# A change to a kernel

A Trainium2 kernel in raw Bass for eight cores. Each change is traced through the code before it is run; then its result is given, and at the end why.

## The inputs

From the reference program:

~~~python
kernel_name = 'mk_sandwich_d1_jaxref_2048_a8a6bc'
def setup_inputs(seed: int = 0):
    np.random.seed(seed)
    _w = jnp.asarray
    def _L0_attn_setup():
        import jax, jax.numpy as jnp
        import numpy as np
        HEADS = 16
        key = jax.random.key(seed)
        ks = jax.random.split(key, 5)
        B, T, D = (2, 2048, 2048)
        s = 0.02
        return {'x': jax.random.normal(ks[0], (B, T, D), dtype=jnp.float32), 'Wq': jax.random.normal(ks[1], (D, D), dtype=jnp.float32) * s, 'Wk': jax.random.normal(ks[2], (D, D), dtype=jnp.float32) * s, 'Wv': jax.random.normal(ks[3], (D, D), dtype=jnp.float32) * s, 'Wo': jax.random.normal(ks[4], (D, D), dtype=jnp.float32) * s}
    _L0_attn_in = _L0_attn_setup()
    def _L0_ffn_setup():
        import jax, jax.numpy as jnp
        import numpy as np
        HIDDEN = 2048
        INTER = 5632
        B, S = (2, 2048)
        def _ternary(key, shape):
            return jax.random.randint(key, shape, -1, 2).astype(jnp.float32)
        key = jax.random.key(seed)
        ks = jax.random.split(key, 7)
        x = jax.random.normal(ks[0], (B, S, HIDDEN), dtype=jnp.float32)
        gate_w = _ternary(ks[1], (INTER, HIDDEN))
        up_w = _ternary(ks[2], (INTER, HIDDEN))
        down_w = _ternary(ks[3], (HIDDEN, INTER))
        gate_s = jax.random.uniform(ks[4], (INTER,), minval=0.01, maxval=0.1, dtype=jnp.float32)
        up_s = jax.random.uniform(ks[5], (INTER,), minval=0.01, maxval=0.1, dtype=jnp.float32)
        down_s = jax.random.uniform(ks[6], (HIDDEN,), minval=0.01, maxval=0.1, dtype=jnp.float32)
        return {'x': x, 'gate_w': gate_w, 'up_w': up_w, 'down_w': down_w, 'gate_s': gate_s, 'up_s': up_s, 'down_s': down_s}
    _L0_ffn_in = _L0_ffn_setup()
    _d = {
        "L0_attn_x": _L0_attn_in["x"],
        "L0_attn_Wq": _L0_attn_in["Wq"],
        "L0_attn_Wk": _L0_attn_in["Wk"],
        "L0_attn_Wv": _L0_attn_in["Wv"],
        "L0_attn_Wo": _L0_attn_in["Wo"],
        "L0_ffn_gate_w": _L0_ffn_in["gate_w"],
        "L0_ffn_up_w": _L0_ffn_in["up_w"],
        "L0_ffn_down_w": _L0_ffn_in["down_w"],
        "L0_ffn_gate_s": _L0_ffn_in["gate_s"],
        "L0_ffn_up_s": _L0_ffn_in["up_s"],
        "L0_ffn_down_s": _L0_ffn_in["down_s"],
    }
    _x0 = _d["L0_attn_x"]
    _d["L0_attn_x"] = jax.random.normal(jax.random.fold_in(jax.random.key(seed), 1), (4, 4096, 2048), dtype=_x0.dtype)
    del _x0
    return _d
~~~

## The kernel

This version passes the check below. Parts that the changes do not touch are left out, as marked.

~~~python
import numpy as np
import concourse.bass as bass
import concourse.mybir as mybir
from concourse.bass_utils import run_bass_kernel_spmd
from contextlib import ExitStack
F32 = mybir.dt.float32
BF16 = mybir.dt.bfloat16
AF = mybir.ActivationFunctionType
ALU = mybir.AluOpType
D = 2048
T = 4096
H = 16
ND = 16
NI = 44
NIG = 11
INTER = 5632
INV_SQRT_T = 1.0 / 64.0
EPS = 1e-5
NT = 32
NA = 18
class Side:
    def __init__(self, k):
        self.k = k
        if k == 0:
            self.own = list(range(NA))
            self.order = list(range(NT))
            self.blocks = [(4, 4), (8, 4), (12, 4), (16, 2), (0, 4)]
            self.npe = {4: 1, 8: 2, 12: 2, 16: 2, 0: 0}
            self.cols = False
            self.lag = {4: 2, 8: 2, 12: 1, 16: 0, 0: 2}
            self.ffn = [4, 4, 4, 3, 3]
            self.npt = 6
            self.q_from = 6
            self.q_gap = 1
            self.q_pre = 2
            self.q_cap = 8.0
            self.o_gap = 2
        else:
            self.own = list(range(NA, NT))
            self.order = self.own + list(range(NA))
            self.blocks = [(18, 4), (22, 4), (26, 4), (30, 2)]
            self.npe = {18: 4, 22: 4, 26: 4, 30: 2}
            self.cols = True
            self.lag = {18: 5, 22: 5, 26: 5, 30: 5}
            self.ffn = [4, 4, 3, 3]
            self.npt = 7
            self.q_from = 30
            self.q_gap = 2
            self.q_pre = 1
            self.q_cap = 4.0
            self.o_gap = 0
        self.keys = list(range(self.own[-1] + 1))
        self.tail = [t for t in self.order if t not in self.keys]
        self.n_own = len(self.own)
        self.t_own = 128 * self.n_own
        self.chunks = []
        for own, tiles in ((True, self.own), (False, [t for t in self.keys if t not in self.own])):
            for n in range(0, len(tiles), 4):
                self.chunks.append((own, n, tiles[n], len(tiles[n:n + 4])))
        self.col = {t0: (t0 - self.own[0]) for t0, n in self.blocks}
SIDES = (Side(0), Side(1))
NOUT = 128 * max(sd.n_own for sd in SIDES)
ENGS = ("sync", "tensor", "vector", "scalar", "gpsimd")
DMAQ = ("qc",) + tuple(f"qx{i}" for i in range(3)) + ("qw0", "qw1") \
    + ("qcd", "qs0", "qs1", "qs2", "qs3", "qk0", "qk1", "qv0", "qv1", "qwq0", "qwq1", "qcast") \
    + tuple(f"qwo{i}" for i in range(4)) + tuple(f"qr{i}" for i in range(3)) \
    + tuple(f"qy{i}" for i in range(3)) + ("qzs0", "qzs1", "qz0", "qz1") \
    + tuple(f"qg{i}" for i in range(3)) + tuple(f"qd{i}" for i in range(5)) \
    + ("qyl0", "qyl1", "qds", "qdr0", "qdr1") + tuple(f"qo{i}" for i in range(4)) + tuple(f"qf{i}" for i in range(4))
SEMS = ("pe", "dve", "act", "pool") + DMAQ
class Rec:
    def __init__(self):
        self.items = {e: [] for e in ENGS}
        self.cnt = {s: 0 for s in SEMS}
        self.common = {e: 0 for e in ENGS}
        self.seen = {e: {} for e in ENGS}
    def wait(self, eng, ev):
        if ev is None:
            return
        sem, val = ev
        if val <= 0 or self.seen[eng].get(sem, 0) >= val:
            return
        self.seen[eng][sem] = val
        self.items[eng].append(("w", sem, val))
    def op(self, eng, fn, waits=(), inc=None):
        for ev in waits:
            self.wait(eng, ev)
        amt = 0
        if inc is not None:
            amt = 16 if inc in DMAQ else 1
            self.cnt[inc] += amt
        self.items[eng].append(("o", fn, inc, amt))
        return (inc, self.cnt[inc]) if inc else None
    def mark(self, sem):
        return (sem, self.cnt[sem])
    def split(self):
        self.common = {e: len(self.items[e]) for e in ENGS}
class Ctx:
    pass
def build_nc():
    nc = bass.Bass("TRN2", target_bir_lowering=False)
    dts = {}
    for name, shape, dt, kind in [
        ("x", [T, D], F32, "ExternalInput"),
        ("wq", [H, 128, 16 * 128], F32, "ExternalInput"),
# ... lines 106 to 127 left out
    ]:
        dts[name] = nc.dram_tensor(name, shape, dt, kind=kind)
# ... lines 130 to 132 left out
    def small(name, shape, dt):
        nonlocal off
        n = shape[1] * (4 if dt == F32 else 2)
        t = nc.alloc_sbuf_tensor_at(name, shape, dt, offset=off)
        off += (n + 31) // 32 * 32
        return t
# ... lines 139 to 165 left out
    A = nc.alloc_sbuf_tensor_at
# ... lines 167 to 171 left out
    sh.ps = [nc.alloc_psum_tensor(f"ps{i}", [128, 1024], F32) for i in range(4)]
    progs = []
    for sd in SIDES:
        c = Ctx()
        c.nc, c.d, c.sd, c.r = nc, dts, sd, Rec()
# ... lines 177 to 183 left out
    with ExitStack() as stack:
        for name in SEMS:
            sems[name] = stack.enter_context(nc.semaphore(name))
        with nc.Block() as blk:
            def mk(ename):
                def emit(E, items):
                    for it in items:
                        if it[0] == "w":
                            E.wait_ge(sems[it[1]], it[2])
                        else:
                            inst = it[1](E)
                            if it[2] is not None:
                                inst.then_inc(sems[it[2]], it[3])
                def f(E):
                    n = progs[0].r.common[ename]
                    assert n == progs[1].r.common[ename]
                    emit(E, progs[0].r.items[ename][:n])
                    side = E.value_load(dts["side"].ap())
                    with E.If(side < 1):
                        emit(E, progs[0].r.items[ename][n:])
                    with E.Else():
                        emit(E, progs[1].r.items[ename][n:])
# ... lines 206 to 212 left out
def layout(c, base):
    nc, sd = c.nc, c.sd
    kk = sd.k
    def A(name, shape, dt, offset):
        return nc.alloc_sbuf_tensor_at(f"{name}_{kk}", shape, dt, offset=base + offset)
    K = 1024
    TK = 128 * len(sd.keys)
# ... lines 220 to 260 left out
    c.qh = [A(f"qh{i}", [128, sd.t_own], BF16, offset=o_q + i * 2 * sd.t_own) for i in range(2)]
# ... lines 262 to 284 left out
def bank(c, i):
    return c.ps[i // 2][:, (i % 2) * 512:(i % 2) * 512 + 512]
def dma(c, eng, sem, out_ap, in_ap, waits=()):
    return c.r.op(eng, lambda E: E.dma_start(out_ap, in_ap), waits=waits, inc=sem)
def mm(c, out, lhsT, rhs, start, stop, waits=(), inc=False):
    return c.r.op("tensor", lambda E: E.matmul(out, lhsT, rhs, start=start, stop=stop),
                  waits=waits, inc="pe" if inc else None)
def tp(c, out, in_, waits=(), inc=False):
    return c.r.op("tensor", lambda E: E.transpose(out, in_, c.idn[:]),
                  waits=waits, inc="pe" if inc else None)
def vop(c, name, *args, waits=(), **kw):
    return c.r.op("vector", lambda E: VEC[name](E, *args, **kw), waits=waits, inc="dve")
def sop(c, name, *args, waits=(), **kw):
    return c.r.op("scalar", lambda E: ACT[name](E, *args, **kw), waits=waits, inc="act")
def pop(c, name, *args, waits=(), **kw):
    return c.r.op("gpsimd", lambda E: VEC[name](E, *args, **kw), waits=waits, inc="pool")
VEC = {
    "copy": lambda E, o, i: E.tensor_copy(o, i),
# ... lines 303 to 311 left out
ACT = {
# ... lines 313 to 315 left out
def evac(c, which, out, in_, waits):
    if which == "act":
        return sop(c, "copy", out, in_, waits=waits)
    return vop(c, "copy", out, in_, waits=waits)
def cast_list(c):
    d = c.d
# ... lines 322 to 331 left out
        for hf in range(2):
# ... lines 333 to 337 left out
def next_cast(c, waits):
    if c.casts:
        o, i = c.casts.pop(0)
        c.ev_cast = dma(c, "gpsimd", "qcast", o, i, waits=waits)
def phase_a(c):
    d, r, sd = c.d, c.r, c.sd
# ... lines 344 to 351 left out
    e0 = r.mark("pool")
    pop(c, "memset", c.ebig[:, 31:32], 1.0, waits=[e0])
    ev_const = pop(c, "memset", c.ebig[:, 63:64], 1.0, waits=[e0])
    ev_w = {}
    ev_x = {}
    def load_x(t):
        w = [ev_apply[t - 3]] if t >= 3 else []
        ev_x[t] = dma(c, "sync", f"qx{t % 3}", c.xst[t % 3][:],
                      d["x"].ap()[t * 128:(t + 1) * 128, :], waits=w)
# ... lines 361 to 372 left out
    r.split()
    sop(c, "act", c.lva[1][:], c.eps[:], AF.Ln, waits=[ev_const])
    def stats(t):
        if t >= NT:
# ... lines 377 to 385 left out
        e = vop(c, "agg", c.mva[b][:], c.bna[b][:], waits=[r.mark("dve")])
        e = sop(c, "act", c.lva[b][:], c.mva[b][:, 1:2], AF.Ln, bias=c.eps[:, 0:1],
                waits=[e, ev_const])
        ev_rs[t] = sop(c, "act", c.rsa[b][:], c.lva[b][:], AF.Exp, scale=-0.5, waits=[e])
    stats(0)
    ev_idn = vop(c, "copy", c.idn[:], c.idf[:], waits=[ev_cf])
    ev_ind = vop(c, "copy", c.ind[:], c.indf[:], waits=[ev_cf])
    c.ev_ind = ev_ind
    def apply(t):
# ... lines 395 to 408 left out
    if sd.tail:
        pop(c, "memset", c.xsum[:], 0.0)
        pop(c, "memset", c.nms[:], 0.0)
        ev_zero = pop(c, "memset", c.sbig[:], 0.0)
    def turn(t, hf):
        b = t % 2
        ob = bank(c, 4 + hf).bitcast(BF16)
        for jj in range(8):
            j = hf * 8 + jj
            w = []
            if jj == 0:
                w = [ev_apply[t], ev_idn] + ([ev_xl[(t - 1, hf)]] if t >= 1 else [])
            e = tp(c, ob[:, jj * 128:(jj + 1) * 128], c.xn[b][:, j * 128:(j + 1) * 128],
                   waits=w, inc=(jj == 7))
        ev_tp[t] = e
        dst = c.xown if t < sd.n_own else c.xoth
        tt = t if t < sd.n_own else t - sd.n_own
        ov = dst[:].rearrange("p (j t) -> p j t", j=16)[:, hf * 8:hf * 8 + 8, tt * 128:(tt + 1) * 128]
        ev_xl[(t, hf)] = sop(c, "copy", ov, ob.rearrange("p (j t) -> p j t", j=8), waits=[e])
    ev_pb = [None] * 4
    ev_store = [None] * 4
    ev_vsmm = [None] * 4
    ct = {"tile": 0, "unit": 0}
    c.ev_kv = {}
    pend = []
    skips = [gt + i for own, t0, gt, nt in sd.chunks for i in range(nt) if gt + i > sd.own[0]]
    def flush_vsum():
        while pend:
            pend.pop(0)()
    vbank = [7 if sd.tail else 6, 6, 6, 6]
    def proj_tile(kind, g, cc, i, slot, who):
        own, t0, gt, nt = sd.chunks[cc]
        p0 = t0 if own else sd.n_own + t0
        pb = ct["tile"] % 4
        ct["tile"] += 1
        w512 = c.wres[1 if kind == "k" else 0]
        src, st = (c.xown, sd.t_own) if own else (c.xoth, 128 * NA)
        W = nt * 128
        for j in range(ND):
            w = []
            if j == 0:
                w = [ev_w[f"{kind}{g}"], ev_pb[pb], ev_xl[(p0 + (nt - 1 if kind == "k" else i), 1)]]
            xs = src[:, j * st + t0 * 128:j * st + t0 * 128 + W]
            if kind == "k":
                e = mm(c, bank(c, pb)[:, 0:W], w512[:, j * 512 + i * 128:j * 512 + (i + 1) * 128], xs,
                       start=(j == 0), stop=(j == ND - 1), waits=w, inc=(j == ND - 1))
            else:
                e = mm(c, bank(c, pb), xs[:, i * 128:(i + 1) * 128], w512[:, j * 512:(j + 1) * 512],
                       start=(j == 0), stop=(j == ND - 1), waits=w, inc=(j == ND - 1))
        flush_vsum()
        w = [e, ev_store[slot], ev_vsmm[slot], ev_idn, ev_ind]
        if slot >= 2:
            w.append(ev_apply[max(t for t in range(NT) if t % 3 == 2)])
        if kind == "k":
            ev = evac(c, who, c.stg[slot][:, i * W:(i + 1) * W], bank(c, pb)[:, 0:W], w)
        else:
            sv = c.stg[slot][:, 0:4 * W].rearrange("p (h t) -> p h t", h=4)[:, :, i * 128:(i + 1) * 128]
            ev = evac(c, who, sv, bank(c, pb).rearrange("p (h t) -> p h t", h=4), w)
            u = gt + i
            first, fin = u == skips[0], u == skips[-1] and not sd.tail
            m = 64 if sd.tail else 128
            def vsum(u=u, sv=sv, ev=ev, slot=slot, first=first, fin=fin):
                w = [ev, ev_const] + ([c.ev_vs] if first else [])
                ev_vsmm[slot] = mm(c, bank(c, vbank[g])[0:m, :], c.ebig[:, 31 - u:31 - u + m], sv, start=first,
                                   stop=fin, waits=w, inc=True)
            if u in skips:
                pend.append(vsum)
        ev_pb[pb] = ev
        return ev
    hh = {"n": 0, "idx": 0}
    done_ln = []
    n_step = 2 * n_key + len(sd.tail)
    def pace(idx):
        if not sd.tail:
            return idx + 6
        n = int(1.3 * idx) + 6
        return n if n <= 2 * n_key else 2 * n_key + int(0.6 * (idx - (2 * n_key - 6) / 1.3))
    def ln_steps(upto):
        while hh["n"] < min(upto, n_step):
            n = hh["n"]
            hh["n"] += 1
            if n < 2 * n_key:
                turn_next(n)
            else:
                t = n_key + n - 2 * n_key
                stats(t + 2)
                apply(t + 1)
    def proj_unit(kind, g, cc):
        slot = ct["unit"] % (4 if hh["n"] == n_step else 2)
        ct["unit"] += 1
        own, t0, gt, nt = sd.chunks[cc]
        W = nt * 128
        p0 = t0 if own else sd.n_own + t0
        evs = []
        for i in range(nt if kind == "v" else 4):
            need = 2 * (p0 + (i + 1 if kind == "v" else nt)) if g == 0 else 0
            ln_steps(need if hh["idx"] < 4 else max(need, pace(hh["idx"])))
            hh["idx"] += 1
            who = "act" if i % 2 == 0 else "dve"
            evs.append(proj_tile(kind, g, cc, i, slot, who))
        scr = d["kscr" if kind == "k" else "vscr"].ap()
        ev_store[slot] = dma(
            c, "scalar", f"qs{slot}",
            scr[g * 4:(g + 1) * 4, :, gt * 128:gt * 128 + W].rearrange("h p t -> p h t"),
            c.stg[slot][:, 0:4 * W].rearrange("p (h t) -> p h t", h=4), waits=evs)
        c.ev_kv.setdefault((kind, g), {})[slot] = ev_store[slot]
    def tail_parts():
        ln_steps(n_step)
        e = sop(c, "act", c.xsum[:], c.xsum[:], AF.Identity, bias=c.nms[:, 0:1], waits=[r.mark("dve")])
        e1 = vop(c, "copy", c.xhi[:], c.xsum[:], waits=[e])
        c.ev_xparts = vop(c, "tt", c.xlo[:], c.xsum[:], c.xhi[:], ALU.subtract, waits=[e1])
    def tail_sum():
        o = bank(c, 4)
        for j in range(ND):
            f = slice(j * 128, (j + 1) * 128)
            mm(c, o[:, j:j + 1], c.xhi[:, f], c.onesb[:, 0:1], start=True, stop=False,
               waits=[c.ev_xparts, ev_const, ev_xl[(n_key - 1, 0)]] if j == 0 else ())
            e = mm(c, o[:, j:j + 1], c.xlo[:, f], c.onesb[:, 0:1], start=False, stop=True, inc=True)
        B = c.sbig[:].rearrange("p (k q) -> p q k", q=64)
        e = vop(c, "copy", B[:, NA, 0:16], o[:, 0:16], waits=[e, ev_zero])
        e = vop(c, "tt", B[:, NA, 16:32], o[:, 0:16], B[:, NA, 0:16], ALU.subtract, waits=[e])
        c.ev_lump = vop(c, "copy", B[:, NA + 32, :], B[:, NA, :], waits=[e])
    def lump(g):
        for k in range(32):
            j = k % 16
            mm(c, bank(c, vbank[g])[0:64, :], c.sbig[:, k * 64:(k + 1) * 64],
               c.wres[0][:, j * 512:(j + 1) * 512], start=False, stop=(k == 31),
               waits=[c.ev_lump, ev_w[f"v{g}"]] if k == 0 else (), inc=(k == 31))
    def vsum_out(g):
        flush_vsum()
        if sd.tail:
            lump(g)
        e = r.mark("pe")
        cols = slice(g * 512, (g + 1) * 512)
        ob = bank(c, vbank[g])
        e1 = vop(c, "copy", c.vs[:, cols], ob[0:64, :], waits=[e])
        c.ev_vs = vop(c, "tt", c.vs[32:64, cols], ob[32:64, :], c.vs[32:64, cols],
                      ALU.subtract, waits=[e1])
    c.ev_vs = None
    def turn_next(H_):
        t, hf = H_ // 2, H_ % 2
        if t < 4:
            turn(t, hf)
            if hf == 1:
                stats(t + 1)
                apply(t + 1)
            if H_ == 7:
                stats(5)
            return
        if hf == 0:
            stats(t + 2)
            apply(t + 1)
        turn(t, hf)
    nch = len(sd.chunks)
    for cc in range(nch):
        proj_unit("v", 0, cc)
        if cc < nch - 2:
            proj_unit("k", 0, cc)
    flush_vsum()
    if not sd.tail:
        vsum_out(0)
    for g in range(1, 4):
        ev_w[f"v{g}"] = dma(c, "gpsimd", "qw0", c.wres[0][:], d["wv"].ap()[g], waits=[r.mark("pe")])
        for cc in range(nch - 2 if g == 1 else 0, nch):
            if g > 1 and cc % 2 == 1:
                next_cast(c, [r.mark("pe")])
            proj_unit("k", g - 1, cc)
        ev_w[f"k{g}"] = dma(c, "gpsimd", "qw1", c.wres[1][:], d["wk"].ap()[g], waits=[r.mark("pe")])
        for cc in range(nch):
            if cc % 2 == 1:
                next_cast(c, [r.mark("pe")])
            if sd.tail and g == 1 and cc == nch - 2:
                tail_parts()
            if sd.tail and g == 1 and cc == nch - 1:
                tail_sum()
            proj_unit("v", g, cc)
        vsum_out(g)
        if g == 1:
# ... lines 587 to 590 left out
    if sd.tail:
        ev_w["v0"] = dma(c, "gpsimd", "qw0", c.wres[0][:], d["wv"].ap()[0], waits=[c.ev_v3])
    for cc in range(nch):
        if cc % 2 == 1:
            next_cast(c, [r.mark("pe")])
        if sd.tail and cc == nch - 2:
            vsum_out(0)
        proj_unit("k", 3, cc)
    c.ev_a_pe = r.mark("pe")
    c.ev_stores = list(ev_store)
    c.ev_pb = ev_pb
def block_units(t0, nt, npe):
    W = 128 * nt
# ... lines 604 to 608 left out
    else:
# ... lines 610 to 612 left out
        diag = [(parts, (m + 1) * 256 + 128, (m * 256, 256))]
    nd = len(full) - npe
    units = [(p, 1024, None, False) for p in full[:min(1, nd)]]
    units += [(p, n, m, not full) for p, n, m in diag]
    units += [(p, 1024, None, False) for p in full[1:nd]]
    units += [(p, 1024, None, True) for p in full[max(nd, 0):]]
    return units
def phase_b(c):
    d, r, sd = c.d, c.r, c.sd
    TO = sd.t_own
    TK = 128 * len(sd.keys)
    NPT = sd.npt
    width = [128 * nt for t0, nt in sd.blocks]
    ev_kl, ev_vl, ev_wq = {}, {}, {}
    ev_head_end = {}
    def load_kv(h):
        s = h % 2
        g = h // 4
        w = [e for kind in "kv" for e in c.ev_kv[(kind, g)].values()]
        if h == 0:
            w += c.ev_ln1
        elif h == 1:
            w += [c.ev_v3]
        else:
            w += [ev_head_end[h - 2]]
        ev_kl[h] = dma(c, "sync", f"qk{s}", c.kh[s][:], d["kscr"].ap()[h][:, 0:TK], waits=w)
        ev_vl[h] = dma(c, "sync", f"qv{s}", c.vh[s][:], d["vscr"].ap()[h][:, 0:TK])
    def load_wq(h):
        s = h % 2
        w = [ev_qlast[h - 2]]
        ev_wq[h] = dma(c, "gpsimd", f"qwq{s}", c.wqh[s][:], d["wq"].ap()[h], waits=w)
    ev_qlast = {}
    ev_q = {}
    st = {"qbank": c.ev_vs}
    pend = []
    def q_ops(h):
        s = h % 2
        ops = []
        for n, (t0, nt) in enumerate(sd.blocks):
            q0 = 128 * (t0 - sd.own[0])
            q1 = q0 + 128 * nt
            for j in range(ND):
                def one(n=n, q0=q0, q1=q1, j=j):
                    w = []
                    if j == 0:
                        w = [ev_wq[h], st["qbank"], c.ev_xown]
                    e = mm(c, bank(c, 7)[:, 0:q1 - q0], c.wqh[s][:, j * 128:(j + 1) * 128],
                           c.xown[:, j * TO + q0:j * TO + q1],
                           start=(j == 0), stop=(j == ND - 1), waits=w, inc=(j == ND - 1))
                    if j < ND - 1:
                        return
                    if n == len(sd.blocks) - 1:
                        ev_qlast[h] = e
                        if h + 2 < H:
                            load_wq(h + 2)
                    def take():
                        we = [e] + ([ev_head_end[h - 2]] if h >= 2 else c.ev_stores)
                        st["qbank"] = sop(c, "copy", c.qh[s][:, q0:q1], bank(c, 7)[:, 0:q1 - q0], waits=we)
                        ev_q[(h, n)] = st["qbank"]
                    pend.append(take)
                ops.append((one, nt / 4.0, j == 0, j == ND - 1))
        return ops
    def flush_q():
        while pend:
            pend.pop(0)()
    c.ev_xown = c.ev_ln1[1]
    load_kv(0)
    load_kv(1)
    ev_zbank = c.ev_vs
    if sd.cols:
        for h in range(H):
            e = mm(c, bank(c, 6)[:, h * sd.n_own:(h + 1) * sd.n_own], c.vs[:, h * 128:(h + 1) * 128],
                   c.ind[:, 0:sd.n_own], start=True, stop=True, waits=[c.ev_vs, c.ev_ind], inc=(h == H - 1))
        ev_zbank = vop(c, "copy", c.vskip[:], bank(c, 6)[:, 0:H * sd.n_own], waits=[e] + c.ev_stores)
    ev_wq.update(enumerate(c.ev_wq0))
    fill = q_ops(0)
    for _ in range(sd.q_pre):
        for _ in range(ND):
            fill.pop(0)[0]()
        flush_q()
    blocks = [(h, n) for h in range(H) for n in range(len(sd.blocks))]
    steps = []
    for bi, (h, n) in enumerate(blocks):
        t0, nt = sd.blocks[n]
        us = block_units(t0, nt, sd.npe[t0])
        for k, u in enumerate(us):
            steps.append((bi, h, n, k, u, k == len(us) - 1))
    N = len(steps)
    per_head = N // H
    ev_qk, ev_exp, ev_sel, ev_pvm, ev_zac, ev_zmm = {}, {}, {}, {}, {}, {}
    ev_last_pv, ev_mul, ev_fold, ev_zlo, ev_zbc, ev_rz = {}, {}, {}, {}, {}, {}
    ev_lnread = {}
    nb = len(blocks)
    all_pe = [t0 == 0 for t0, nt in sd.blocks]
    pv_step, pv_at, mul_step = [], {}, {}
    at_sum, at_ln, at_mul = {}, {}, {}
    for s, (bi, h, n, k, u, last) in enumerate(steps):
        p = max(s + 2, pv_step[-1] if s else 0)
        if k == 0 and bi >= 2:
            p = max(p, mul_step[bi - 2] + sd.o_gap)
        if len(pv_at.get(p, ())) == 2:
            p += 1
        pv_step.append(p)
        pv_at.setdefault(p, []).append(s)
        assert s < NPT or pv_step[s - NPT] <= s
        if last:
            late = sd.lag[sd.blocks[n][0]]
            if not all_pe[n]:
                at_sum.setdefault(p + late, []).append(bi)
            at_ln.setdefault(p + 1 + late, []).append(bi)
            at_mul.setdefault(p + 2 + late, []).append(bi)
            mul_step[bi] = p + 2 + late
    def S(s):
        return c.ps[s % 2]
    def by_pe(s):
        return steps[s][4][3]
    def qk(s):
        bi, h, n, k, u, last = steps[s]
        K, Q = c.kh[h % 2], c.qh[h % 2]
        o = S(s)
        q0 = 128 * (sd.blocks[n][0] - sd.own[0])
        w = [ev_kl[h], ev_q[(h, n)]]
        w += [ev_exp[s - 2]] if s >= 2 else c.ev_pb
        for m, (kt, c0, pc, pw) in enumerate(u[0]):
            ev_qk[s] = mm(c, o[:, pc:pc + pw], K[:, kt * 128:(kt + 1) * 128],
                          Q[:, q0 + c0:q0 + c0 + pw], start=True, stop=True,
                          waits=w if m == 0 else (), inc=(m == len(u[0]) - 1))
    def exp(s):
        bi, h, n, k, u, last = steps[s]
        P, o = c.pt[s % NPT], S(s)
        w = [ev_qk[s]]
        if s >= NPT:
            w += [ev_pvm[s - NPT], ev_zac.get(s - NPT), ev_zmm.get(s - NPT)]
        else:
            w += [c.ev_a_pe, c.ev_vs]
        ev_exp[s] = sop(c, "act", P[:, 0:u[1]], o[:, 0:u[1]], AF.Exp, scale=INV_SQRT_T, waits=w)
        ev_sel[s] = ev_exp[s]
        if u[2]:
            a, st_ = u[2]
            v = P[:, a:a + 2 * st_].rearrange("p (a b) -> p a b", a=2)[:, :, 0:128]
            ev_sel[s] = pop(c, "causal", v, [[0, 2], [1, 128]], c.one, waits=[ev_exp[s]])
    def skipped(n):
        t0, nt = sd.blocks[n]
        return c.ind[:, sd.col[t0]:sd.col[t0] + nt].unsqueeze(2).to_broadcast([64, nt, 128])
    def pv(s):
        bi, h, n, k, u, last = steps[s]
        V, P = c.vh[h % 2], c.pt[s % NPT]
        W = width[n]
        o = bank(c, 4 + bi % 2)
        w = []
        if k == 0:
            w = [ev_mul[bi - 2]] if bi >= 2 else [c.ev_ln1[1]]
            if not sd.cols:
                mm(c, o[:, 0:W], c.vs[:, h * 128:(h + 1) * 128], skipped(n),
                   start=True, stop=False, waits=w + [c.ev_vs, c.ev_ind])
        for m, (kt, c0, pc, pw) in enumerate(u[0]):
            fin = m == len(u[0]) - 1
            ev_pvm[s] = mm(c, o[:, c0:c0 + pw], V[:, kt * 128:(kt + 1) * 128], P[:, pc:pc + pw],
                           start=(sd.cols and k == 0 and m == 0), stop=(last and fin),
                           waits=w + [ev_sel[s], ev_vl[h]] if m == 0 else (), inc=fin)
        if last:
            ev_last_pv[bi] = ev_pvm[s]
            if n == len(sd.blocks) - 1:
                ev_head_end[h] = ev_pvm[s]
    z_open = {}
    def zmm(s):
        bi, h, n, k, u, last = steps[s]
        P = c.pt[s % NPT]
        W = width[n]
# ... lines 782 to 794 left out
    def zcols(bi, us):
        W = width[blocks[bi][1]]
        parts = [(s, p[2]) for s in us for p in steps[s][4][0]]
        assert len(parts) % 4 == 0
        for i, (s, pc) in enumerate(parts):
            j = i % 4
            ev_zmm[s] = r.op("tensor", lambda E, j=j, s=s, pc=pc, i=i: E.matmul(
                bank(c, 6)[32 * j:32 * j + 32, 0:W], c.ones32[:], c.pt[s % NPT][:, pc:pc + W],
                start=(i < 4), stop=(i >= len(parts) - 4), tile_position=(0, 32 * j)),
                waits=[ev_sel[s], ev_lnread[bi - 1] if bi >= 1 else ev_zbank],
                inc="pe" if i == len(parts) - 1 or parts[i + 1][0] != s else None)
    def zbc(bi):
        W = width[blocks[bi][1]]
        zb = bank(c, 6)[:, 0:W]
        mm(c, zb, c.onesb[:], c.zhi[:, 0:W], start=sd.cols, stop=False, waits=[ev_zlo[bi]])
        ev_zbc[bi] = mm(c, zb, c.onesb[:], c.zlo[:, 0:W], start=False, stop=True, inc=True)
    def zacc(s):
        bi, h, n, k, u, last = steps[s]
        P, Z = c.pt[s % NPT], c.zad
        W = width[n]
        e = [ev_sel[s], r.mark("dve")]
        if k == 0:
            cn = c.cnt[:, n * 8:(n + 1) * 8].unsqueeze(2).to_broadcast([128, 8, 128])
            ev_zac[s] = vop(c, "tt", Z[:].rearrange("p (a b) -> p a b", a=8), cn,
                            P[:].rearrange("p (a b) -> p a b", a=8), ALU.add, waits=e + [c.ev_c])
            return
        runs = []
        for m, (kt, c0, pc, pw) in enumerate(u[0]):
            z0 = m * W + c0
            if runs and runs[-1][0] + runs[-1][2] == z0 and runs[-1][1] + runs[-1][2] == pc:
                runs[-1][2] += pw
            else:
                runs.append([z0, pc, pw])
        for z0, pc, pw in runs:
            ev_zac[s] = vop(c, "tt", Z[:, z0:z0 + pw], Z[:, z0:z0 + pw], P[:, pc:pc + pw], ALU.add,
                            waits=e)
    def combine(bi):
        Z = c.zad
        W = width[blocks[bi][1]]
        half = 512
        while half >= W:
            o = c.zr if sd.cols and half == W else Z
            w = [r.mark("dve")]
            ev_fold[bi] = vop(c, "tt", o[:, 0:half], Z[:, 0:half], Z[:, half:2 * half], ALU.add, waits=w)
            half //= 2
    def split(bi):
        W = width[blocks[bi][1]]
        Z, e = c.zad, ev_fold[bi]
        if sd.cols:
            Z = c.zr
            u = end_unit[bi]
            e = vop(c, "tt", Z[:, 0:W], Z[:, 0:W], bank(c, 6)[:, 0:W], ALU.add, waits=[e, ev_zmm[u]])
        w = [e] + [ev_zbc[b] for b in (bi - 1, bi - 2) if b in ev_zbc]
        e = vop(c, "copy", c.zhi[:, 0:W], Z[:, 0:W], waits=w)
        ev_zlo[bi] = vop(c, "tt", c.zlo[:, 0:W], Z[:, 0:W], c.zhi[:, 0:W], ALU.subtract, waits=[e])
    def lnexp(bi):
        W = width[blocks[bi][1]]
        w = [ev_zbc[bi]] + ([ev_mul[bi - 1]] if bi >= 1 else [])
        ev_lnread[bi] = sop(c, "act", c.rz[:, 0:W], bank(c, 6)[:, 0:W], AF.Ln, waits=w)
        ev_rz[bi] = sop(c, "act", c.rz[:, 0:W], c.rz[:, 0:W], AF.Exp, scale=-1.0, waits=[ev_lnread[bi]])
    def mul(bi):
        h, n = blocks[bi]
        W = width[n]
        a0 = h * TO + 128 * (sd.blocks[n][0] - sd.own[0])
        if sd.cols:
            for t in range(sd.blocks[n][1]):
                x = h * sd.n_own + sd.blocks[n][0] - sd.own[0] + t
                q = slice(t * 128, (t + 1) * 128)
                ev_mul[bi] = vop(c, "stt", c.aall[:, a0 + t * 128:a0 + (t + 1) * 128],
                                 bank(c, 4 + bi % 2)[:, q], c.vskip[:, x:x + 1], c.rz[:, q], ALU.add, ALU.mult,
                                 waits=[ev_rz[bi], ev_last_pv[bi], c.ev_a_pe, ev_zbank])
            return
        ev_mul[bi] = vop(c, "tt", c.aall[:, a0:a0 + W], bank(c, 4 + bi % 2)[:, 0:W], c.rz[:, 0:W],
                         ALU.mult, waits=[ev_rz[bi], ev_last_pv[bi], c.ev_a_pe])
    z_at = {}
    for s in range(N):
        if all_pe[steps[s][2]]:
            z_at.setdefault(pv_step[s] + 2, []).append(s)
    def passes(s):
        return sum(p[3] for p in steps[s][4][0]) / 512.0
    share = 0.25 if sd.cols else 1.0
    end_unit = {steps[s][0]: s for s in range(N)}
    mean = (sum(2 * passes(s) + (share * passes(s) if by_pe(s) else 0) for s in range(per_head))
            + ND * sum(nt for t0, nt in sd.blocks) / 4.0) / per_head
    first_step = {}
    for s in range(N):
        first_step.setdefault((steps[s][1], steps[s][2]), s)
    fs = {"credit": 0.0, "next": (0, sd.q_pre), "free": 0}
    def pop_fill(s):
        f, cost, first, last = fill.pop(0)
        f()
        if last:
            fs["free"] = s + sd.q_gap
            h, n = fs["next"]
            fs["next"] = (h, n + 1) if n + 1 < len(sd.blocks) else (h + 1, 0)
        return cost
    for s in range(N + 12):
        if s < N:
            bi, h, n, k, u, last = steps[s]
            if s % per_head == sd.q_from and h + 1 < H:
                fill.extend(q_ops(h + 1))
            if s % per_head == 0 and h >= 1:
                next_cast(c, [r.mark("pe")])
                if sd.k == 0:
                    next_cast(c, [r.mark("pe")])
            qk(s)
        work = passes(s) if s < N else 0
        for p in pv_at.get(s, ()):
            pv(p)
            work += passes(p)
            if by_pe(p) and not all_pe[steps[p][2]]:
                if not sd.cols:
                    zmm(p)
                    work += passes(p)
                elif steps[p][5]:
                    b = steps[p][0]
                    us = [q for q in range(p - 8, p + 1) if q >= 0 and steps[q][0] == b and by_pe(q)]
                    zcols(b, us)
                    work += share * sum(passes(q) for q in us)
        for p in z_at.get(s, ()):
            zmm(p)
            work += passes(p)
        for b in at_sum.get(s, ()):
            zbc(b)
        if s < N and s % per_head == 2 and 1 <= h < H - 1:
            load_kv(h + 1)
        fs["credit"] = min(fs["credit"] + mean - work, sd.q_cap)
        while fill and ((fs["credit"] > 0 and (not fill[0][2] or s >= fs["free"]))
                        or first_step[fs["next"]] <= s + 4):
            fs["credit"] -= pop_fill(s)
            if pend and fill and first_step[fs["next"]] <= s + 4:
                flush_q()
        for b in at_mul.get(s, ()):
            mul(b)
        if s < N:
            exp(s)
        flush_q()
        for b in at_ln.get(s, ()):
            lnexp(b)
        if 1 <= s < N + 1 and not by_pe(s - 1):
            zacc(s - 1)
            if by_pe(s):
                combine(steps[s][0])
                if not sd.cols:
                    split(steps[s][0])
        for p in pv_at.get(s, ()):
            if sd.cols and steps[p][5]:
                split(steps[p][0])
    while c.casts:
        next_cast(c, [])
    c.ev_q_done = ev_qlast[H - 1]
    c.ev_head14 = ev_head_end[H - 2]
    c.ev_b_pe = r.mark("pe")
    c.ev_b_dve = r.mark("dve")
    c.ev_b_act = r.mark("act")
    c.ev_b_pool = r.mark("pool")
    c.ev_mulof = {}
    for i, (t0, nt) in enumerate(sd.blocks):
        for t in range(nt):
            c.ev_mulof[t0 + t - sd.own[0]] = ev_mul[nb - len(sd.blocks) + i]
    c.ev_exp_last = ev_exp[N - 1]
def phase_w(c):
    d, r, sd = c.d, c.r, c.sd
    TO = sd.t_own
    tiles = [t0 + t - sd.own[0] for t0, nt in sd.blocks for t in range(nt)]
    NW = len(tiles)
    c.tiles = tiles
    place = [(b, k) for b, m in enumerate(sd.ffn) for k in range(m)]
    c.first = [place.index((b, 0)) for b in range(len(sd.ffn))]
    ev_wo = []
    for ds in range(4):
# ... lines 966 to 985 left out
    def ring(n, ds):
        return (4 * n + ds + 2) % 6
# ... lines 988 to 1003 left out
    def post(n):
        s2, s3 = n % 2, n % 3
        t = tiles[n]
        X = c.xy[s3]
        for ds in range(4):
            vop(c, "bn", c.bna[s2][:, ds * 6:(ds + 1) * 6], bank(c, ring(n, ds)), waits=[ev_mm[(n, ds)]])
        e = vop(c, "agg", c.mva[s2][:], c.bna[s2][:], waits=[r.mark("dve")])
        e1 = sop(c, "act", c.lva[s2][:], c.mva[s2][:, 1:2], AF.Ln, bias=c.eps[:, 0:1], waits=[e])
        e1 = sop(c, "act", c.rsa[s2][:], c.lva[s2][:], AF.Exp, scale=-0.5, waits=[e1])
        e2 = vop(c, "stt", c.nma[s2][:], c.mva[s2][:, 0:1], -1.0, c.rsa[s2][:], ALU.mult, ALU.mult,
                 waits=[e1])
        e3 = sop(c, "act", X[:], X[:], AF.Identity, bias=c.nma[s2][:, 0:1], waits=[e2, ev_xl[n]])
        for ds in range(4):
            sl = slice(ds * 512, (ds + 1) * 512)
# ... lines 1018 to 1025 left out
        e = vop(c, "agg", c.mvb[s2][:], c.bnb[s2][:], waits=[r.mark("dve")])
        e1 = sop(c, "act", c.lvb[s2][:], c.mvb[s2][:, 1:2], AF.Ln, bias=c.eps[:, 0:1], waits=[e])
        e1 = sop(c, "act", c.rsb[s2][:], c.lvb[s2][:], AF.Exp, scale=-0.5, waits=[e1])
        w = [e1, e] + ([ev_tp[n - 2]] if n >= 2 else [c.ev_q_done])
        ev_z[n] = vop(c, "ts", c.zn[s2][:], X[:], c.mvb[s2][:, 0:1], c.rsb[s2][:, 0:1],
                      ALU.subtract, ALU.mult, waits=w)
    def turn(n):
        s2 = n % 2
        t = tiles[n]
        for hf in range(2):
# ... lines 1036 to 1044 left out
            w = [e, ev_zst.get(n - 2)]
            ev_ev[(n, hf)] = sop(c, "copy", c.zst[s2][:, hf * 1024:(hf + 1) * 1024], ob, waits=w)
        blk, k = place[n]
        ev_zst[n] = dma(c, "scalar", f"qzs{s2}",
# ... lines 1049 to 1075 left out
def phase_c(c):
    d, r, sd = c.d, c.r, c.sd
    NB = len(sd.ffn)
    L = c.NW - 1
# ... lines 1080 to 1082 left out
    def slot_free(i):
        n = max(n for n in range(c.NW) if n % 3 == i)
        return [c.ev_yst[n], c.ev_zw[n], c.ev_w_pe]
    def load_slab(k):
        if k >= len(slabs) or k in ev_slab:
            return
        b, ig, n = slabs[k]
        s = k % 3
        w = [ev_slab_done[k - 3]] if k >= 3 else [c.ev_w_pe]
        ev_slab[k] = dma(c, "sync", f"qg{s}", c.slab[s][:], d[n + "c"].ap()[ig], waits=w)
    def load_dp(k):
        if k >= NB * 44 or k in ev_dp:
            return
        s = k % 5
        if k >= 5:
            w = [ev_dp_done[k - 5]]
        else:
            w = [c.ev_w_pe, c.ev_zst[L - 1], c.ev_zst[L], c.ev_tpw[L]]
        kk = k % 44
        ds, q = kk // 11, kk % 11
        ev_dp[k] = dma(c, "sync", f"qd{s}", c.dp[s][:],
                       d["dwc"].ap()[ds][:, q * 2048:(q + 1) * 2048], waits=w)
    def load_zt(b):
        if b >= NB:
            return
        last = c.first[b] + sd.ffn[b] - 1
        w = [c.ev_zst[last - 1], c.ev_zst[last], c.ev_w_pe]
        if b >= 2:
            w.append(ev_up_done[b - 2])
        if b == 1:
            w += [c.ev_zst[L - 1], c.ev_zst[L], c.ev_tpw[L]]
        n = 2048 * sd.ffn[b]
        c.ev_zt[b] = dma(c, "sync", f"qz{b % 2}", c.zt[b % 2][:, 0:n], d["zscr"].ap()[b][:, 0:n], waits=w)
    all_slots = slot_free(0) + slot_free(1) + slot_free(2)
    ev_up_done = {}
    ev_bank = {b: c.ev_bankw.get(b) for b in range(6)}
    ev_bank[6] = None
    ev_bank[7] = None
    ev_sg = [None] * 4
    ev_h = {}
    ev_hall_free = c.ev_w_pe
    ev_dsb = None
    ev_fst = [None] * 4
    plain = ([0, 1, 2, 3], [4, 5, 6, 7])
    last = [c.ring(L, ds) for ds in range(4)]
    free = [b for b in range(6) if b not in last]
    first_banks = (free + last[:2], last[2:] + [6, 7])
    if sd.k == 0:
        load_zt(0)
# ... lines 1132 to 1135 left out
    ev_ya = {}
    def last_quarter(b, ev_dr, ev_yr):
        W = 128 * sd.ffn[b]
        nt = sd.ffn[b]
        for t in range(nt):
            F = c.fall[:, t * D:(t + 1) * D]
            Y = c.yr[t]
            row = c.tiles[c.first[b] + t]
            for i in range(NI):
                part, off = (0, i * 512) if i < 32 else (1, (i - 32) * 512)
                w = [ev_bank[4 + t]] if i == 0 else []
                if t == 0:
                    w.append(ev_dr[part])
                e = mm(c, bank(c, 4 + t), c.hall[:, i * W + t * 128:i * W + (t + 1) * 128],
                       c.dr[part][:, off:off + 512], start=(i == 0), stop=(i == NI - 1),
                       waits=w, inc=(i == NI - 1))
            ev = vop(c, "tt", F[:, 1536:2048], bank(c, 4 + t), c.dsb[:, 1536:2048], ALU.mult,
                     waits=[e, ev_dsb, ev_fst[t]])
            ev = vop(c, "bn", c.bn4[:, t * 24 + 18:t * 24 + 24], F[:, 1536:2048], waits=[ev])
            mv, lv, rs = c.mv4[:, 2 * t:2 * t + 2], c.lv4[:, t:t + 1], c.rs4[:, t:t + 1]
            ev = vop(c, "agg", mv, c.bn4[:, t * 24:(t + 1) * 24], waits=[ev])
            e1 = sop(c, "act", lv, mv[:, 1:2], AF.Ln, bias=c.eps[:, 0:1], waits=[ev])
            e1 = sop(c, "act", rs, lv, AF.Exp, scale=-0.5, waits=[e1])
            e2 = vop(c, "stt", c.nma[t % 2][:], mv[:, 0:1], -1.0, rs, ALU.mult, ALU.mult, waits=[e1])
            for hf in range(2):
                sl = slice(hf * 1024, (hf + 1) * 1024)
                e3 = sop(c, "act", Y[:, sl], Y[:, sl], AF.Identity, bias=c.nma[t % 2][:, 0:1],
                         waits=[e2, ev_yr[t]])
                e4 = vop(c, "stt", F[:, sl], F[:, sl], rs, Y[:, sl], ALU.mult, ALU.add, waits=[e3])
                ev = dma(c, "sync", f"qf{t}", d["out"].ap()[row * 128:(row + 1) * 128, sl], F[:, sl],
                         waits=[e4])
            ev_out.append(ev)
    for b in range(NB):
        nt = sd.ffn[b]
        W = 128 * nt
        f0 = c.first[b]
        lastb = b == NB - 1
        ev_dr, ev_yr = [None] * 2, [None] * nt
        early = range(0, 4) if b % 2 == 1 else range(8, 11)
        def load_dr(q, ev):
            part, o = (0, q) if q < 8 else (1, q - 8)
            ev_dr[part] = dma(c, "sync", f"qdr{part}", c.dr[part][:, o * 2048:(o + 1) * 2048],
                              d["dwc"].ap()[3][:, q * 2048:(q + 1) * 2048], waits=[ev])
        def load_yr(t):
            ev_yr[t] = dma(c, "sync", f"qf{t}", c.yr[t][:], d["yscr"].ap()[c.tiles[f0 + t]],
                           waits=[ev_up_done[b], c.ev_yst[f0 + t]])
        for ig in range(NIG):
            k = 2 * (b * NIG + ig)
            gb, ub = first_banks if b == 0 and ig == 0 else plain
            for jj in range(4):
                for j in range(ND):
                    w = []
                    if j == 0:
                        w = [c.ev_zt[b], ev_slab[k], ev_bank[gb[jj]]]
                    e = mm(c, bank(c, gb[jj])[:, 0:W], c.slab[k % 3][:, j * 512 + jj * 128:j * 512 + (jj + 1) * 128],
                           c.zt[b % 2][:, j * W:(j + 1) * W],
                           start=(j == 0), stop=(j == ND - 1), waits=w, inc=(j == ND - 1))
                it = ig * 4 + jj
                w = [e, ev_sg[jj]]
                if b == 0 and ig == 0:
                    w += slot_free(2)
                ev_silu[jj] = sop(c, "act", c.sg[jj][:, 0:W], bank(c, gb[jj])[:, 0:W], AF.Silu,
                                  scale=c.gs2[:, it:it + 1], waits=w)
                ev_bank[gb[jj]] = ev_silu[jj]
# ... lines 1200 to 1207 left out
            for jj in range(4):
                for j in range(ND):
                    w = []
                    if j == 0:
                        w = [ev_slab[k + 1], ev_bank[ub[jj]]]
                    e = mm(c, bank(c, ub[jj])[:, 0:W],
                           c.slab[(k + 1) % 3][:, j * 512 + jj * 128:j * 512 + (jj + 1) * 128],
                           c.zt[b % 2][:, j * W:(j + 1) * W],
                           start=(j == 0), stop=(j == ND - 1), waits=w, inc=(j == ND - 1))
                it = ig * 4 + jj
                ev_h[it] = vop(c, "stt", c.hall[:, it * W:(it + 1) * W], bank(c, ub[jj])[:, 0:W],
# ... lines 1219 to 1290 left out
        var = c.mv4[:, 0:2 * nt].rearrange("p (t k) -> p t k", k=2)[:, :, 1:2].rearrange("p t k -> p (t k)")
        e1 = sop(c, "act", c.lv4[:, 0:nt], var, AF.Ln, bias=c.eps[:, 0:1], waits=[em])
        e1 = sop(c, "act", c.rs4[:, 0:nt], c.lv4[:, 0:nt], AF.Exp, scale=-0.5, waits=[e1])
        for t in range(nt):
            F = c.fall[:, t * D:(t + 1) * D]
# ... lines 1296 to 1298 left out
            for hf in range(2):
# ... lines 1300 to 1302 left out
                el = dma(c, "gpsimd", f"qyl{hf}", c.yl[hf][:],
                         d["yscr"].ap()[row][:, hf * 1024:(hf + 1) * 1024], waits=w)
                FF = c.fall[:, t * D + hf * 1024:t * D + (hf + 1) * 1024]
                ev_ya[n] = pop(c, "tt", FF, FF, c.yl[hf][:], ALU.add, waits=[el, ea])
            ev_fst[t] = dma(c, "gpsimd", f"qo{t}", d["out"].ap()[row * 128:(row + 1) * 128, :], F,
                            waits=[ev_ya[n - 1], ev_ya[n]])
    for e in ev_out:
        r.wait("sync", e)
_NC_CACHE = {}
def kernel(L0_attn_x, L0_attn_Wq, L0_attn_Wk, L0_attn_Wv, L0_attn_Wo,
# ... lines 1313 to 1315 left out
    x = np.asarray(L0_attn_x, dtype=f)
    def cols(w, n):
        w = np.asarray(w, dtype=f)
        return np.ascontiguousarray(
            w.reshape(16, 128, -1, n).transpose(2, 1, 0, 3)).reshape(-1, 128, 16 * n)
# ... lines 1321 to 1333 left out
    for sd in SIDES:
        after = np.zeros((32, NA), dtype=f)
# ... lines 1336 to 1338 left out
        for n, (t0, nt) in enumerate(sd.blocks):
            col = after.sum(0)[t0 - sd.own[0]:t0 - sd.own[0] + nt]
            cnt[n] = np.tile(col * nt / 8.0, 8 // nt)
# ... lines 1342 to 1350 left out
        in_maps.append(dict(x=np.ascontiguousarray(x[b][rows]), wq=wq, wk=wk, wv=wv, wo=wo, gw=gw, uw=uw, dw=dw,
                            gs2=gs2, us2=us2, dsb=dsb, ident=ident, ind=tabs[k][0], cnt=tabs[k][1],
                            side=np.array([[k]], dtype=np.int32)))
# ... lines 1354 to 1356 left out
        b, sd = core // 2, SIDES[core % 2]
# ... lines 1358 to 1360 left out
~~~

## The check

Each version is built for the chip and then run in the instruction-level simulator with its race detector on. The run must end, and the outputs must be finite and agree with the reference within bounds. A version can fail by a data race, a semaphore race, a deadlock, NaN or inf, wrong values, a read of memory that it has not written, or a refusal by the build. The simulator fills memory that was never written with NaN and refuses most reads of bytes that still belong to an earlier tile.

## Change 1, to the kernel above

~~~diff
--- before.py
+++ after.py
@@ -41,10 +41,10 @@
             self.blocks = [(18, 4), (22, 4), (26, 4), (30, 2)]
             self.npe = {18: 4, 22: 4, 26: 4, 30: 2}
             self.cols = True
-            self.lag = {18: 5, 22: 5, 26: 5, 30: 5}
+            self.lag = {18: 4, 22: 4, 26: 4, 30: 4}
             self.ffn = [4, 4, 3, 3]
             self.npt = 7
-            self.q_from = 30
+            self.q_from = 24
             self.q_gap = 2
             self.q_pre = 1
             self.q_cap = 4.0
@@ -436,7 +436,7 @@
         while pend:
             pend.pop(0)()
     vbank = [7 if sd.tail else 6, 6, 6, 6]
-    def proj_tile(kind, g, cc, i, slot, who):
+    def proj_tile(kind, g, cc, i, slot, who, amid=None):
         own, t0, gt, nt = sd.chunks[cc]
         p0 = t0 if own else sd.n_own + t0
         pb = ct["tile"] % 4
@@ -446,6 +446,8 @@
         W = nt * 128
         for j in range(ND):
             w = []
+            if j == ND // 2 and amid:
+                amid()
             if j == 0:
                 w = [ev_w[f"{kind}{g}"], ev_pb[pb], ev_xl[(p0 + (nt - 1 if kind == "k" else i), 1)]]
             xs = src[:, j * st + t0 * 128:j * st + t0 * 128 + W]
@@ -503,9 +505,10 @@
         for i in range(nt if kind == "v" else 4):
             need = 2 * (p0 + (i + 1 if kind == "v" else nt)) if g == 0 else 0
             ln_steps(need if hh["idx"] < 4 else max(need, pace(hh["idx"])))
+            amid = (lambda n=need + 2: ln_steps(n)) if hh["idx"] < 3 else None
             hh["idx"] += 1
             who = "act" if i % 2 == 0 else "dve"
-            evs.append(proj_tile(kind, g, cc, i, slot, who))
+            evs.append(proj_tile(kind, g, cc, i, slot, who, amid))
         scr = d["kscr" if kind == "k" else "vscr"].ap()
         ev_store[slot] = dma(
             c, "scalar", f"qs{slot}",
@@ -667,7 +670,8 @@
                             load_wq(h + 2)
                     def take():
                         we = [e] + ([ev_head_end[h - 2]] if h >= 2 else c.ev_stores)
-                        st["qbank"] = sop(c, "copy", c.qh[s][:, q0:q1], bank(c, 7)[:, 0:q1 - q0], waits=we)
+                        cp = pop if sd.cols else sop
+                        st["qbank"] = cp(c, "copy", c.qh[s][:, q0:q1], bank(c, 7)[:, 0:q1 - q0], waits=we)
                         ev_q[(h, n)] = st["qbank"]
                     pend.append(take)
                 ops.append((one, nt / 4.0, j == 0, j == ND - 1))
@@ -879,7 +883,7 @@
     first_step = {}
     for s in range(N):
         first_step.setdefault((steps[s][1], steps[s][2]), s)
-    fs = {"credit": 0.0, "next": (0, sd.q_pre), "free": 0}
+    fs = {"credit": 0.0, "next": (0, sd.q_pre), "free": 0, "pe": 0.0, "act": 0.0, "exp": [0.0, 0.0]}
     def pop_fill(s):
         f, cost, first, last = fill.pop(0)
         f()
@@ -899,6 +903,8 @@
                     next_cast(c, [r.mark("pe")])
             qk(s)
         work = passes(s) if s < N else 0
+        fs["pe"] = max(fs["pe"], fs["exp"][-2] + 0.8) + work
+        scores = fs["pe"]
         for p in pv_at.get(s, ()):
             pv(p)
             work += passes(p)
@@ -918,18 +924,31 @@
             zbc(b)
         if s < N and s % per_head == 2 and 1 <= h < H - 1:
             load_kv(h + 1)
+        fs["pe"] += work - (passes(s) if s < N else 0)
         fs["credit"] = min(fs["credit"] + mean - work, sd.q_cap)
+        while (sd.cols and fill and (not fill[0][2] or s >= fs["free"]) and fs["credit"] > -sd.q_cap
+               and fs["pe"] + 0.5 < fs["exp"][-1] + 0.8):
+            cost = pop_fill(s)
+            fs["credit"] -= cost
+            fs["pe"] += cost
         while fill and ((fs["credit"] > 0 and (not fill[0][2] or s >= fs["free"]))
                         or first_step[fs["next"]] <= s + 4):
-            fs["credit"] -= pop_fill(s)
+            cost = pop_fill(s)
+            fs["credit"] -= cost
+            fs["pe"] += cost
             if pend and fill and first_step[fs["next"]] <= s + 4:
                 flush_q()
         for b in at_mul.get(s, ()):
             mul(b)
         if s < N:
             exp(s)
+            fs["act"] = max(fs["act"], scores + 1.5) + 0.4 + 2.1 * passes(s)
+            fs["exp"] = [fs["exp"][-1], fs["act"]]
+        if not sd.cols:
+            fs["act"] += 2.3 * len(pend)
         flush_q()
         for b in at_ln.get(s, ()):
+            fs["act"] += 5.5 * width[blocks[b][1]] / 512.0
             lnexp(b)
         if 1 <= s < N + 1 and not by_pe(s - 1):
             zacc(s - 1)
~~~

### Trace

**Step 1. The hunks in order.**
- `Side(1)`: `lag` 5 to 4 for all four blocks and `q_from` 30 to 24. This moves the emission steps of `zbc`, `lnexp` and `mul` (bank 6, `rz`, banks 4 and 5) and the start of the Q fill (bank 7, `wqh`, `qh`).
- `proj_tile` gains `amid`, called at j = 8 of the 16-matmul group in banks 0..3.
- `proj_unit` passes `amid` for `hh["idx"] < 3`. It calls `ln_steps(need + 2)`, which reaches `turn` on banks 4 and 5.
- `take` in `q_ops`: `cp = pop if sd.cols else sop`. On side 1 the copy of bank 7 into `qh` goes to gpsimd and increments `pool`.
- `fs` gains `pe`, `act` and `exp`, which are Python numbers only.
- The step loop updates these numbers and gains a second `while` that pops fill matmuls on side 1.

**Step 2. Lag and assertion.** Can `lag` 4 trip `assert s < NPT or pv_step[s - NPT] <= s`? `pv_step` is at least s + 2, and for k == 0 at least `mul_step[bi - 2] + sd.o_gap`. A smaller `late` gives `mul_step = p + 6` instead of p + 7, so that term only shrinks.

Does `zbc(b)` still follow `split(b)`? `split` is called in the step where the last PV is emitted, p. `zbc` comes at p + 4, so `ev_zlo[bi]` exists and is waited. `lnexp` at p + 5 waits `ev_zbc[bi]`, and `mul` at p + 6 waits `ev_rz[bi]`, which was recorded one step earlier.

Bank 6 is protected in `zcols` by the wait on `ev_lnread[bi - 1]`. That key must exist when `zcols` is emitted; the lnexp of block bi - 1 now comes one step earlier than before. Nothing here is made tighter.

**Step 3. Q fill from step 24.** For head h + 1, `take` needs `ev_head_end[h - 1]`. That PV is emitted only a few steps into head h, well before `s % per_head == 24`. `ev_wq[h + 1]` was recorded when the last group of head h - 1 called `load_wq(h + 1)`.

Is the overwrite of `qh[(h + 1) % 2]` ordered? `we` holds `ev_head_end[h - 1]`. That event is on PE and comes after the scores of head h - 1, whose matmuls complete in program order as the Trainium skill's TensorE page states. So the slot is free.

**Step 4. `amid`, first trips.** On side 0, idx 0 has `need = 2 * (0 + 1) = 2`. `ln_steps(2)` emits turns (0,0) and (0,1), then `stats(1)` and `apply(1)`. At j = 8, `ln_steps(4)` emits turns (1,0) and (1,1), then `stats(2)` and `apply(2)`.

Does the transpose break the open accumulation? It writes `bank(c, 4 + hf)`, and the group is in `bank(c, pb)` with pb in 0..3. A zero region is one bank, so the written bits of `pb` stay.

Can PE wait on itself? Turn (1,0) waits `ev_apply[1]` and `ev_xl[(0,0)]`, both derived from work emitted earlier. The unfinished projection is waited on only by its own evacuation, emitted after j = 15. The bodies of `apply` and `stats` are left out, so their waits are not judged. At idx 1, `need = 4` is already met and `amid` runs to 6; idx 2 is alike, to 8. Side 1 has p0 = 0 for its first own chunk numbering only if `t0` counts from 0, and `chunks` stores n first, so the numbers agree.

**Step 5. The new copy on gpsimd.** The lines are:

`cp = pop if sd.cols else sop`
`st["qbank"] = cp(c, "copy", c.qh[s][:, q0:q1], bank(c, 7)[:, 0:q1 - q0], waits=we)`

Side 1 sets `self.cols = True`, so `cp` is `pop`. That helper records `lambda E: VEC[name](E, *args, **kw)` on the `"gpsimd"` list, and `VEC["copy"]` is `E.tensor_copy(o, i)`.

Which memory is the input in? `bank(c, 7)` is `c.ps[3][:, 512:1024]`, and `sh.ps` comes from `nc.alloc_psum_tensor(f"ps{i}", [128, 1024], F32)`. It is therefore PSUM, and the destination `qh` is SBUF.

Is that legal for the engine? The Trainium skill's PSUM page says GpSimd has no PSUM read or write port, and that any GpSimd operation with a PSUM operand fails the back end's verifier. The instruction has no legal form.

**Step 6. Is the line reached on every build?** With `q_pre = 1` on side 1, `phase_b` pops 16 entries of `q_ops(0)`. The sixteenth appends `take`, and `flush_q()` runs it before the step loop. For n = 0, q0 = 0 and q1 = 512, so the copy reads all 512 columns of bank 7.

Both sides are emitted into one program under `E.If(side < 1)` and `E.Else()`, so side 1's instruction is built regardless of the core. It recurs for 4 blocks times 16 heads, 64 times.

Did gpsimd use PSUM elsewhere in the printed code? `pop` calls touch `ebig`, `xsum`, `nms`, `sbig`, `pt` and `fall`/`yl`, all SBUF. This copy is the only PSUM operand handed to gpsimd.

**Step 7. Ordering around that copy.** `st["qbank"]` becomes a `pool` event. The next group's j = 0 matmul waits on it, and `qk` waits `ev_q[(h, n)]`. The semaphore side is sound: each waiter names the new event, and gpsimd is the only engine that increments `pool`. The fault is the operand, not the order.

**Step 8. The new fill loop.** Can a group start in bank 7 before the pending `take` is recorded? After a last matmul, `fs["free"] = s + 2`, and the loop refuses an entry with `fill[0][2]` while `s < fs["free"]`. `flush_q()` runs at the end of step s, so `st["qbank"]` is current by then.

`fs["exp"][-2]` is defined, because the list always has two entries. Both loops test `fill` before indexing it. The loop ends, since each pop raises `pe` and lowers `credit`. No second fault appears.

**Step 9. Weighing.** The schedule model, the lag, and the mid-group transposes trace cleanly as far as printed. The gpsimd `tensor_copy` out of PSUM bank 7 is certain on every schedule and is met while the program is built, ahead of any simulated result. The forecast is a refusal by the build.

Verdict before the run: the build refuses it (chance of passing: 2 in 100).

### Result

The version was refused by the build.

~~~text
ValueError: I-59222 (InstTensorCopy): ins[0], tensor 'ps3', is in PSUM, which the Pool engine (nc.gpsimd) cannot read or write, and the compiler refuses it. Issue this instruction on nc.vector or nc.scalar, or give it a tensor in SBUF
  line 205, in f: emit(E, progs[1].r.items[ename][n:])
  line 194, in emit: inst = it[1](E)
  line 300, in <lambda>: return c.r.op("gpsimd", lambda E: VEC[name](E, *args, **kw), waits=waits, inc="pool")
  line 302, in <lambda>: "copy": lambda E, o, i: E.tensor_copy(o, i),
~~~

## Trying a fix

Step 5 found it: InstTensorCopy's ins[0] `ps3` is `bank(c, 7)`, handed to gpsimd by `cp = pop if sd.cols else sop`. The repair needs an engine that can read PSUM; `vop` supplies one and still keeps side 1's copy off scalar. No other printed `pop` takes PSUM.

~~~diff
--- before.py
+++ after.py
@@ -671,5 +671,5 @@
                     def take():
                         we = [e] + ([ev_head_end[h - 2]] if h >= 2 else c.ev_stores)
-                        cp = pop if sd.cols else sop
+                        cp = vop if sd.cols else sop
                         st["qbank"] = cp(c, "copy", c.qh[s][:, q0:q1], bank(c, 7)[:, 0:q1 - q0], waits=we)
                         ev_q[(h, n)] = st["qbank"]
~~~

VectorE reads PSUM and writes `qh` in SBUF, so the refusal goes. The `dve` event reaches `st["qbank"]` and `ev_q`; every wait names an earlier recorded event, so no cycle forms. `ev_head_end` or `c.ev_stores` still guards `qh`. The main risk is a left-out overlay that relied on scalar order, or a fault in the left-out `stats` and `apply` met by `amid`; the waits on all stores make the first unlikely. Chance of passing: 89 in 100.

The patched version passed the check.

The run confirms that `vop` cures the refusal; the patched version was not run on a chip. The lag, `amid` and the new fill loop passed together, so none is proven alone. The patch gives up gpsimd's part: 64 copies now queue on vector beside `zacc` and `mul`. `sop` would also be legal, but returns them to scalar. The forecast's risk of an overlay was a guess at left-out lines.

## Why change 1 failed

The rule that decides is that Pool can neither read nor write PSUM. The message states it, and the Trainium skill's PSUM page says the same. The rule concerns the operand, so no wait could have made the copy legal. Before the change, `take` used `sop` on both sides, and ScalarE may read PSUM.

On a chip. The build refuses this version, so no program exists and nothing reaches a chip.

The trace in hindsight. The forecast of a refusal was right, and step 5 decided it. The recounts of steps 2, 3, 4 and 6 hold, 64 copies included.

Step 8 reaches a true conclusion by an incomplete argument. Its "so `st["qbank"]` is current by then" tests only the added loop. The older loop's clause `first_step[fs["next"]] <= s + 4` ignores `fs["free"]`. That does no harm here. The same clause forces a group to finish by the step 4 before its block's first step, so a last matmul popped by the added loop at step s belongs to a block whose first step is s + 4 or later. The next block starts later still, the clause is false for it, and `flush_q()` comes first.

Step 4 left `apply` and `stats` unjudged, and said so. The refusal settled only the operand. The patched version then passed with the lag, `amid` and the fill in place, which agrees with steps 2, 4 and 8 for the program as a whole.

To carry over. When a change moves a copy to gpsimd through a helper, resolve each operand to its allocation, and look for PSUM on either side. When a second loop pops from the same queue, test every clause of the older loop against work still pending.
